# Sigmoid of a weighted sum over time, then a biased linear layer

A Trainium2 kernel in raw Bass, and a series of changes to it. Each change is traced through the code, then its result is given.

The kernel runs four stages, each taking half of the batch rows and half of the `S` columns, with explicit semaphores ordering the engines. The sync engine streams `x` into the five slots of `ring` and the six slots of `nat`; GpSimd weighs and sums the first four or six time steps in `nat`, and the tensor engine transposes the other tiles and those sums into the PSUM banks `xbank`, from which the vector engine accumulates into `acc`. The scalar engine applies the sigmoid, and `h` and `W2` are each split into a rounded high part and a low remainder. The tensor engine forms each output from high-high, high-low and low-high matmuls in two `pbank` banks, interleaved with the transposes by the step schedule in `STRETCHES`; the last four outputs are formed after the transposes, in `xbank` banks. A "keep" stage's outputs are copied into `y` by the scalar engine, the following "last" stage's are added by the vector engine, and the finished tiles are stored by DMA.

## The reference

~~~python
import numpy as np
import jax
import jax.numpy as jnp
def _softmax(x, axis=-1):
    return jax.nn.softmax(x, axis=axis)
def _gelu(x):
    return jax.nn.gelu(x, approximate=True)
def _silu(x):
    return jax.nn.silu(x)
def _sigmoid(x):
    return jax.nn.sigmoid(x)
def _layernorm(x, axis=-1, eps=1e-05):
    m = jnp.mean(x, axis=axis, keepdims=True)
    v = jnp.var(x, axis=axis, keepdims=True)
    return (x - m) / jnp.sqrt(v + eps)
def _scatter_add(tgt, idx, src, axis=0):
    return tgt.at[idx].add(src)
def _segment_sum(src, seg, n):
    return jax.ops.segment_sum(src, seg, n)
kernel_name = 'mk_rec_standalone_d1_rec_r8_17ae1a'
def setup_inputs(seed: int=0):
    np.random.seed(seed)
    _w = jnp.asarray
    def _rec_inputs():
        import jax
        import jax.numpy as jnp
        _rk = jax.random.key(seed)
        r_x = -0.000104943 + 0.999951 * jax.random.normal(jax.random.fold_in(_rk, 1), (1024, 24, 1024), jnp.float32)
        return r_x
    r_x = _rec_inputs()
    def _L0_rec_setup():
        import jax, jax.numpy as jnp
        import numpy as np
        B = 1024
        T = 24
        S = 1024
        key = jax.random.key(seed)
        k1, k2, k3, k4, k5 = jax.random.split(key, 5)
        x = jax.random.normal(k1, (B, T, S), dtype=jnp.float32)
        W1 = jax.random.normal(k2, (S, T), dtype=jnp.float32) * (1.0 / np.sqrt(T))
        b1 = jax.random.normal(k3, (S,), dtype=jnp.float32) * 0.01
        W2 = jax.random.normal(k4, (S, S), dtype=jnp.float32) * (1.0 / np.sqrt(S))
        b2 = jax.random.normal(k5, (S,), dtype=jnp.float32) * 0.01
        return {'x': x, 'W1': W1, 'b1': b1, 'W2': W2, 'b2': b2}
    _L0_rec_all = _L0_rec_setup()
    _L0_rec_in = {k: v for k, v in _L0_rec_all.items() if k in ('W1', 'b1', 'W2', 'b2')}
    del _L0_rec_all
    return {'r_x': r_x, 'L0_rec_W1': _L0_rec_in['W1'], 'L0_rec_b1': _L0_rec_in['b1'], 'L0_rec_W2': _L0_rec_in['W2'], 'L0_rec_b2': _L0_rec_in['b2']}
def reference(r_x, L0_rec_W1, L0_rec_b1, L0_rec_W2, L0_rec_b2):
    import jax
    import jax.numpy as jnp
    def _L0_rec_ref(x, W1, b1, W2, b2):
        import jax, jax.numpy as jnp
        import numpy as np
        B = 1024
        T = 24
        S = 1024
        h = jax.nn.sigmoid(jnp.einsum('bts,st->bs', x, W1) + b1)
        return h @ W2.T + b2
    y = _L0_rec_ref(r_x, L0_rec_W1, L0_rec_b1, L0_rec_W2, L0_rec_b2)
    return y
_drawn_inputs = setup_inputs
def setup_inputs(seed=0):
    import zlib
    import numpy as np
    out = dict(_drawn_inputs(seed))
    spreads = {}
    factors = {'L0_rec_b1': 8.0, 'L0_rec_b2': 3.149}
    for name, (base, spread) in spreads.items():
        noise = np.random.default_rng([zlib.crc32(name.encode()), seed]).standard_normal(out[name].shape)
        drawn = base * np.exp(spread * noise) if base else spread * noise
        out[name] = jnp.asarray(drawn.astype(out[name].dtype))
    for name, factor in factors.items():
        out[name] = (out[name] * factor).astype(out[name].dtype)
    return out
~~~

## The kernel

This version passes the check below.

~~~python
from contextlib import ExitStack
import concourse.bass as bass
from concourse import mybir
F32 = mybir.dt.float32
F32R = mybir.dt.float32r
ALU = mybir.AluOpType
ACT = mybir.ActivationFunctionType
P = 128
BANK = 512
STAGES = (
    (0, 0, 4, 0, (2, 3, 5, 7, 9, 11, 13, 15, 17, 18), "keep"),
    (0, 4, 6, 0, (0, 2, 3, 5, 6, 8, 9, 11, 12, 14, 15, 17), "last"),
    (4, 0, 6, 6, (0, 2, 3, 5, 6, 8, 9, 11, 12, 14, 18, 20, 21, 23), "keep"),
    (4, 4, 6, 10, (1, 3, 4, 6, 7, 9, 11, 13), "last"),
)
CUT = 2
NC = 4
def rec_kernel(nc, x, W1, b1, W2, b2, out):
    B, T, S = x.shape
    O = W2.shape[0]
    JT = BANK // P
    SC = S // P
    OH = O // BANK
    NS = len(STAGES)
    LAST = NS - 1
    RING = 5
    NATS = 6
    XBANKS = 6
    REST = 12
    assert (B, T, S, O) == (2 * BANK, 24, 1024, 1024)
    pools = [s[2] for s in STAGES]
    splits = [s[3] for s in STAGES]
    fate = [s[5] for s in STAGES]
    NK0, NK = pools[0], max(pools)
    HALF = JT // 2
    halves = [[(0, CUT), (CUT, JT - CUT)] if r else [(0, JT)] for r in splits]
    loads = [[(t, 0, JT) for t in range(pools[i], T - splits[i])] for i in range(NS)]
    for i in range(NS):
        loads[i] += [(t, *half) for half in halves[i] for t in range(T - splits[i], T) if splits[i]]
    units = []
    for i in range(NS):
        order = []
        for t, row, n in loads[i]:
            if t == T - 2:
                order += [("n", 0, c, row, n) for c in range(NC)]
            order += [("x", t, c, row, n) for c in range(NC)]
        units.append(order)
    first_unit = [sum(len(o) for o in units[:i]) for i in range(NS)]
    UNITS = sum(len(o) for o in units)
    sums = [[(c, *half) for half in halves[i] for c in range(NC)] for i in range(NS)]
    sums[LAST] = [(c, 0, CUT) for c in range(NC)] + [(c, j, 1) for j in range(CUT, JT) for c in range(NC)]
    first_sum = [sum(len(o) for o in sums[:i]) for i in range(NS)]
    TAIL = NC
    OUTS = OH * JT
    kept_at = [OUTS * sum(f == "keep" for f in fate[:i]) for i in range(NS)]
    added_at = [OUTS * sum(f != "keep" for f in fate[:i]) for i in range(NS)]
    SUBS = JT // min(CUT, JT - CUT)
    held, use_end, signals = {}, [], {}
    for i in range(NS):
        for v, (t, row, n) in enumerate(loads[i]):
            if v and n < JT and loads[i][v - 1][2] == n and held[i, loads[i][v - 1][0], loads[i][v - 1][1]][1] + 2 <= JT // n:
                sub = held[i, loads[i][v - 1][0], loads[i][v - 1][1]][1] + 1
            else:
                use_end.append(0)
                sub = 0
            use = len(use_end) - 1
            signals[use % RING, sub] = signals.get((use % RING, sub), 0) + 16
            held[i, t, row] = (use, sub, signals[use % RING, sub])
            use_end[use] = first_unit[i] + units[i].index(("x", t, NC - 1, row, n))
    parts = [(i, k, f) for i in range(NS) for k in range(pools[i]) for f in range(2)]
    first_part = [2 * sum(pools[:i]) for i in range(NS)]
    def sum_turned(i, f):
        return first_unit[i] + max(v for v, u in enumerate(units[i])
                                   if u[0] == "n" and u[3] < (f + 1) * HALF and u[3] + u[4] > f * HALF) + 1
    def sums_made(m):
        return m + 1 - 2 * (parts[m][0] + 1)
    def sum_end(i, p):
        c, row, n = sums[i][p]
        return first_unit[i] + max(v for v, u in enumerate(units[i]) if u[2] == c and u[3] <= row < u[3] + u[4]) + 1
    def sum_of(i, c, j):
        return max(p for p, (sc, row, n) in enumerate(sums[i]) if sc == c and row <= j < row + n)
    def unit_before(i, v):
        c, row, n = units[i][v][2:]
        same = [w for w in range(v) if units[i][w][2] == c and units[i][w][3] < row + n and units[i][w][3] + units[i][w][4] > row]
        return same[-1] if same else None
    x_v = x.rearrange("(j p) t s -> p j t s", p=P)
    out_v = out.rearrange("(j p) o -> p j o", p=P)
    w2_v = W2.rearrange("(h j p) s -> h p j s", p=P, j=JT)
    with ExitStack() as ctx:
        def sb(name, shape, dt=F32):
            return ctx.enter_context(nc.sbuf_tensor(name, shape, dt))
        def sem(name):
            return ctx.enter_context(nc.semaphore(name))
        ring = sb("ring", [P, RING, JT, BANK])
        nat = sb("nat", [P, NATS, HALF, BANK])
        w_hi = sb("w_hi", [P, SC, O], F32R)
        w_lo = sb("w_lo", [P, SC, O], F32R)
        y = sb("y", [P, JT, O])
        acc = sb("acc", [P, NC, BANK])
        h = sb("h", [P, NC, BANK])
        h_hi = sb("h_hi", [P, NC, BANK], F32R)
        h_lo = sb("h_lo", [P, NC, BANK], F32R)
        w1all = sb("w1all", [P, NK, S])
        b2x = sb("b2x", [P, O], F32R)
        ones = sb("ones", [P, P], F32R)
        w1 = sb("w1", [P, SC * T])
        b1row = sb("b1row", [SC, P])
        b1col = sb("b1col", [P, SC])
        ident = sb("ident", [P, P])
        xbank = [ctx.enter_context(nc.psum_tensor(f"xbank{n}", [P, BANK], F32)) for n in range(XBANKS)]
        pbank = [ctx.enter_context(nc.psum_tensor(f"pbank{n}", [P, BANK], F32)) for n in range(2)]
        x_loaded = [[sem(f"x_loaded{n}_{k}") for k in range(SUBS)] for n in range(RING)]
        nat_loaded = [sem(f"nat_loaded{n}") for n in range(NATS)]
        w2_loaded = [sem(f"w2_loaded{n}") for n in range(OH)]
        w1_loaded = sem("w1_loaded")
        b1_loaded = sem("b1_loaded")
        b2_loaded = sem("b2_loaded")
        b2_zeroed = sem("b2_zeroed")
        b2_rounded = sem("b2_rounded")
        b2_ready = sem("b2_ready")
        ones_ready = sem("ones_ready")
        ident_zeroed = sem("ident_zeroed")
        ident_ready = sem("ident_ready")
        set_turned = sem("set_turned")
        set_kept = sem("set_kept")
        w2_turned = sem("w2_turned")
        w_hi_ready = sem("w_hi_ready")
        w_lo_ready = sem("w_lo_ready")
        unit_turned = sem("unit_turned")
        unit_added = sem("unit_added")
        nat_weighed = sem("nat_weighed")
        nat_added = sem("nat_added")
        h_ready = sem("h_ready")
        h_hi_ready = sem("h_hi_ready")
        h_lo_ready = sem("h_lo_ready")
        tail_hi = sem("tail_hi")
        tail_lo = sem("tail_lo")
        out_summed = sem("out_summed")
        part_kept = sem("part_kept")
        y_added = sem("y_added")
        group_stored = [sem(f"group_stored{n}") for n in range(2)]
        stored = sem("stored")
        block = ctx.enter_context(nc.Block())
        def out_half(n):
            j, oh = divmod(n, OH)
            return j, slice(oh * BANK, (oh + 1) * BANK)
        def steps_of(i):
            return 3 * NC + (fate[i] == "keep")
        def part_end(i):
            return first_unit[i] + max(v for v, u in enumerate(units[i]) if u[3] == 0) + 1
        AHEAD = 16
        LATE = 8
        HEAD = OH * CUT * steps_of(LAST)
        STRETCHES = (
            (OUTS * steps_of(0), first_unit[1] + 2 * NC, first_unit[1] + len(units[1]) * 4 // 5),
            (OUTS * steps_of(1), first_unit[2] + 2 * NC, part_end(2) + NC),
            (AHEAD, part_end(2) + 2 * NC, first_unit[3]),
            (OUTS * steps_of(2) - AHEAD - LATE, first_unit[3], part_end(3)),
            (LATE, part_end(3), part_end(3) + 2 * NC),
            (HEAD - REST, part_end(3) + 2 * NC, UNITS),
        )
        tiles_to = [0]
        for order in units:
            for unit in order:
                tiles_to.append(tiles_to[-1] + unit[4])
        def steps_due(u):
            due = 0
            for steps, a, b in STRETCHES:
                if u >= a:
                    due += -(-steps * (tiles_to[min(u + 1, b)] - tiles_to[a]) // (tiles_to[b] - tiles_to[a]))
            return due
        def steps_to(outs):
            return sum(steps_of(g // OUTS) for g in range(outs))
        def out_end(g):
            i, n = divmod(g, OUTS)
            if any(n == OH * row for row, _ in halves[i]):
                return steps_to(g + 1) + 2 * NC + (fate[i] == "keep")
            return steps_to(g + 1)
        def outs_due(u):
            return sum(out_end(g) <= steps_due(u) for g in range((NS - 1) * OUTS + OH * CUT))
        EARLY, SETN = 1 + NK0, 1 + 2 * NK
        SETS = {4 + q: q for q in range(EARLY)}
        SETS.update({38 + 2 * q: EARLY + q for q in range(SETN - EARLY)})
        ROWS = [(0, k) for k in range(NK0)] + [(1, k) for k in range(NK)] + [(0, k) for k in range(NK0, NK)]
        W2S = {14 + 3 * m if m < SC else 58 + 3 * (m - SC): m for m in range(OH * SC)}
        @block.sync
        def _(sp):
            sp.dma_start(w1[:, :].rearrange("p (c t) -> p c t", t=T),
                         W1.rearrange("(c p) t -> p c t", p=P)).then_inc(w1_loaded, 16)
            m = 0
            for i, (j0, c0, _, _, places, _) in enumerate(STAGES):
                for at, (t, row, n) in enumerate(loads[i]):
                    if at in places:
                        s, k, f = parts[m]
                        if m >= NATS and parts[m - NATS][1] < pools[parts[m - NATS][0]] - 1:
                            sp.wait_ge(nat_added, sums_made(m - NATS + 2))
                        elif m >= NATS:
                            sp.wait_ge(unit_turned, sum_turned(parts[m - NATS][0], parts[m - NATS][2]))
                        sj, sc = STAGES[s][0] + HALF * f, STAGES[s][1]
                        sp.dma_start(nat[:, m % NATS, :, :],
                                     x_v[:, sj:sj + HALF, k, sc * P:(sc + NC) * P]).then_inc(nat_loaded[m % NATS], 16)
                        m += 1
                    use, sub, _ = held[i, t, row]
                    if use >= RING and sub == 0:
                        sp.wait_ge(unit_turned, use_end[use - RING] + 1)
                    sp.dma_start(ring[:, use % RING, sub * n:(sub + 1) * n, :],
                                 x_v[:, j0 + row:j0 + row + n, t, c0 * P:(c0 + NC) * P]).then_inc(x_loaded[use % RING][sub], 16)
                    if i == 0 and at == 1:
                        sp.dma_start(y[:, :, :], w2_v[0]).then_inc(w2_loaded[0], 16)
                    if i == 0 and at == 13:
                        sp.wait_ge(w2_turned, SC)
                        sp.dma_start(y[:, :, :], w2_v[1]).then_inc(w2_loaded[1], 16)
            for n in range(OUTS):
                j, cols = out_half(n)
                sp.wait_ge(y_added, added_at[LAST] + n + 1)
                sp.dma_start(out_v[:, JT + j, cols], y[:, j, cols]).then_inc(stored, 16)
            sp.wait_ge(stored, 16 * OUTS)
            sp.wait_ge(group_stored[0], 32)
            sp.wait_ge(group_stored[1], 32)
        @block.tensor
        def _(pe):
            def turn_unit(i, v):
                u = first_unit[i] + v
                kind, t, c, row, n = units[i][v]
                if u >= XBANKS:
                    pe.wait_ge(unit_added, u + 1 - XBANKS)
                end = first_part[i] + 2 * pools[i]
                if kind == "x":
                    use, sub, value = held[i, t, row]
                    if c == 0:
                        pe.wait_ge(x_loaded[use % RING][sub], value)
                elif c == 0:
                    pe.wait_ge(nat_added, sums_made(end - 2 + (row + n - 1) // HALF))
                for a in range(n):
                    if kind == "x":
                        tile = ring[:, use % RING, sub * n + a, c * P:(c + 1) * P]
                    else:
                        tile = nat[:, (end - 2 + (row + a) // HALF) % NATS, (row + a) % HALF, c * P:(c + 1) * P]
                    mm = pe.transpose(xbank[u % XBANKS][:, a * P:(a + 1) * P], tile, ident[:, :])
                mm.then_inc(unit_turned, 1)
            def turn_set(q):
                if q == EARLY:
                    pe.wait_ge(w_lo_ready, SC)
                elif q >= 2:
                    pe.wait_ge(set_kept, q - 1)
                if q == 0:
                    pe.wait_ge(b1_loaded, 16)
                    pe.transpose(pbank[0][:, 0:SC], b1row[:, :], ident[0:SC, 0:SC]).then_inc(set_turned, 1)
                    return
                if q == 1:
                    pe.wait_ge(w1_loaded, 16)
                half, k = ROWS[q - 1]
                for a in range(4):
                    row = w1[:, bass.ds((half * 4 + a) * T + k, 1)].to_broadcast([P, P])
                    mm = pe.transpose(pbank[q % 2][:, a * P:(a + 1) * P], row, ident[:, :])
                mm.then_inc(set_turned, 1)
            def turn_w2(m):
                n, c = divmod(m, SC)
                if c == 0:
                    pe.wait_ge(w2_loaded[n], 16)
                    pe.wait_ge(set_kept, (EARLY, SETN)[n])
                if m >= 2:
                    pe.wait_ge(w_lo_ready, m - 1)
                for j in range(JT):
                    mm = pe.transpose(pbank[m % 2][:, j * P:(j + 1) * P], y[:, j, c * P:(c + 1) * P], ident[:, :])
                mm.then_inc(w2_turned, 1)
            def product_step(step):
                i = max(s for s in range(NS) if steps_to(OUTS * s) <= step)
                per, bias = steps_of(i), int(fate[i] == "keep")
                half = max(r for r, (row, _) in enumerate(halves[i]) if steps_to(OUTS * i) + OH * row * per <= step)
                row = halves[i][half][0]
                k = step - steps_to(OUTS * i) - OH * row * per
                high = 2 * NC + bias
                n, r = divmod(k, per)
                if k < 2 * high:
                    n, r = divmod(k, high)
                elif k < 2 * per:
                    n, r = (k - 2 * high) // NC, high + (k - 2 * high) % NC
                first = n == 0
                n += OH * row
                j, cols = out_half(n)
                if r == 0:
                    if i == 0 and n == 0:
                        pe.wait_ge(w_lo_ready, OH * SC)
                        pe.wait_ge(b2_ready, 1)
                        pe.wait_ge(ones_ready, 1)
                    back, at = divmod(OUTS * i + n - 2, OUTS)
                    if back >= 0 and fate[back] == "keep":
                        pe.wait_ge(part_kept, kept_at[back] + at + 1)
                    if back >= 0 and fate[back] != "keep":
                        pe.wait_ge(y_added, added_at[back] + at + 1)
                rows = slice(j * P, (j + 1) * P)
                if r < bias:
                    pe.matmul(pbank[n % 2][:, :], ones[:, :], b2x[:, cols], start=True, stop=False)
                    return
                if r < high:
                    c, a, w = (r - bias) // 2, h_hi, (w_hi, w_lo)[(r - bias) % 2]
                    if first:
                        pe.wait_ge(h_hi_ready, first_sum[i] + sum_of(i, c, j) + 1)
                else:
                    c, a, w = r - high, h_lo, w_hi
                    if first:
                        pe.wait_ge(h_lo_ready, first_sum[i] + sum_of(i, c, j) + 1)
                mm = pe.matmul(pbank[n % 2][:, :], a[:, c, rows], w[:, STAGES[i][1] + c, cols],
                               start=r == 0, stop=r == per - 1)
                if r == per - 1:
                    mm.then_inc(out_summed, 1)
            pe.wait_ge(ident_ready, 1)
            for i in range(NS):
                for v in range(len(units[i])):
                    turn_unit(i, v)
                    if i == 0 and v in SETS:
                        turn_set(SETS[v])
                    if i == 0 and v in W2S:
                        turn_w2(W2S[v])
                    for step in range(steps_due(first_unit[i] + v - 1), steps_due(first_unit[i] + v)):
                        product_step(step)
            for step in range(steps_due(UNITS - 1), steps_to(OUTS * LAST + OH * CUT)):
                product_step(step)
            for n in range(OH * CUT, OUTS):
                j, cols = out_half(n)
                bank = xbank[(UNITS + n - OH * CUT) % XBANKS]
                pe.wait_ge(unit_added, UNITS - XBANKS + n - OH * CUT + 1)
                for c in range(NC):
                    if n % OH == 0:
                        pe.wait_ge(tail_lo, sum_of(LAST, c, j) - TAIL + 1)
                    for k, (a, w) in enumerate(((h_hi, w_hi), (h_hi, w_lo), (h_lo, w_hi))):
                        mm = pe.matmul(bank[:, :], a[:, c, j * P:(j + 1) * P], w[:, STAGES[LAST][1] + c, cols],
                                       start=c == 0 and k == 0, stop=c == NC - 1 and k == 2)
                mm.then_inc(out_summed, 1)
        @block.vector
        def _(dve):
            def add_unit(i, v):
                u = first_unit[i] + v
                kind, t, c, row, n = units[i][v]
                bank, total = xbank[u % XBANKS][:, :n * P], acc[:, c, row * P:(row + n) * P]
                weight = w1[:, bass.ds((STAGES[i][1] + c) * T + t, 1)]
                dve.wait_ge(unit_turned, u + 1)
                before = unit_before(i, v)
                if before is None:
                    if i > 0:
                        dve.wait_ge(h_ready, first_sum[i - 1] + sum_of(i - 1, c, JT - 1) + 1)
                    nc.vector.tensor_scalar(total, bank, weight, None, ALU.mult).then_inc(unit_added, 1)
                    return
                dve.wait_ge(unit_added, first_unit[i] + before + 1)
                if kind == "n":
                    nc.vector.tensor_tensor(total, bank, total, ALU.add).then_inc(unit_added, 1)
                else:
                    nc.vector.scalar_tensor_tensor(out=total, in0=bank, scalar=weight, in1=total,
                                                   op0=ALU.mult, op1=ALU.add).then_inc(unit_added, 1)
            def split_w2(m):
                n, c = divmod(m, SC)
                cols = slice(n * BANK, (n + 1) * BANK)
                dve.wait_ge(w_hi_ready, m + 1)
                nc.vector.tensor_tensor(w_lo[:, c, cols], pbank[m % 2][:, :], w_hi[:, c, cols].bitcast(F32),
                                        ALU.subtract).then_inc(w_lo_ready, 1)
            def low_part(i, p):
                c, row, n = sums[i][p]
                rows = slice(row * P, (row + n) * P)
                dve.wait_ge(h_hi_ready, first_sum[i] + p + 1)
                nc.vector.tensor_tensor(h_lo[:, c, rows], h[:, c, rows], h_hi[:, c, rows].bitcast(F32),
                                        ALU.subtract).then_inc(h_lo_ready, 1)
            lows = {}
            for i in range(NS):
                if splits[i]:
                    lows.update({part_end(i) + NC + 2 * c: (i, c) for c in range(NC)})
                if i < LAST:
                    lows.update({first_unit[i + 1] + NC + 2 * c: (i, len(sums[i]) - NC + c) for c in range(NC)})
            def add_out(i, n, bank):
                j, cols = out_half(n)
                dve.wait_ge(out_summed, OUTS * i + n + 1)
                dve.wait_ge(part_kept, kept_at[i - 1] + n + 1)
                nc.vector.tensor_tensor(y[:, j, cols], bank[:, :], y[:, j, cols], ALU.add).then_inc(y_added, 1)
            dve.wait_ge(w1_loaded, 16)
            for i in range(NS):
                for v in range(len(units[i])):
                    u = first_unit[i] + v
                    add_unit(i, v)
                    if i == 0 and v - 2 in W2S:
                        split_w2(W2S[v - 2])
                    if u in lows:
                        low_part(*lows[u])
                    for g in range(outs_due(u - 2), outs_due(u - 1)):
                        if fate[g // OUTS] != "keep":
                            add_out(g // OUTS, g % OUTS, pbank[g % 2])
            for p in range(TAIL, len(sums[LAST])):
                c, j, _ = sums[LAST][p]
                rows = slice(j * P, (j + 1) * P)
                dve.wait_ge(h_ready, first_sum[LAST] + p + 1)
                nc.vector.tensor_copy(h_hi[:, c, rows], h[:, c, rows]).then_inc(tail_hi, 1)
                dve.wait_ge(tail_hi, p - TAIL + 1)
                nc.vector.tensor_tensor(h_lo[:, c, rows], h[:, c, rows], h_hi[:, c, rows].bitcast(F32),
                                        ALU.subtract).then_inc(tail_lo, 1)
            for g in range(outs_due(UNITS - 2), OUTS * LAST + OH * CUT):
                add_out(LAST, g - OUTS * LAST, pbank[g % 2])
            for n in range(OH * CUT, OUTS):
                add_out(LAST, n, xbank[(UNITS + n - OH * CUT) % XBANKS])
        @block.scalar
        def _(act):
            act.dma_start(b1row[:, :], b1.rearrange("(c p) -> c p", p=P)).then_inc(b1_loaded, 16)
            for p in (0, 32):
                act.dma_start(h[p:p + 1, 0:OH, :], b2.rearrange("(a h n) -> a h n", a=1, n=BANK)).then_inc(b2_loaded, 16)
            def keep_set(q):
                act.wait_ge(set_turned, q + 1)
                if q == 0:
                    nc.scalar.copy(b1col[:, :], pbank[0][:, 0:SC]).then_inc(set_kept, 1)
                    return
                half, k = ROWS[q - 1]
                nc.scalar.copy(w1all[:, k, half * BANK:(half + 1) * BANK], pbank[q % 2][:, :]).then_inc(set_kept, 1)
            def high_w2(m):
                n, c = divmod(m, SC)
                act.wait_ge(w2_turned, m + 1)
                nc.scalar.copy(w_hi[:, c, n * BANK:(n + 1) * BANK], pbank[m % 2][:, :]).then_inc(w_hi_ready, 1)
            act.wait_ge(b2_loaded, 32)
            act.wait_ge(b2_zeroed, 1)
            for p in (0, 32):
                nc.scalar.copy(b2x[p:p + 1, :].rearrange("a (h n) -> a h n", n=BANK),
                               h[p:p + 1, 0:OH, :]).then_inc(b2_rounded, 1)
            for q in range(EARLY):
                keep_set(q)
            for m in range(SC):
                high_w2(m)
            for q in range(EARLY, SETN):
                keep_set(q)
            for m in range(SC, OH * SC):
                high_w2(m)
            def keep_out(i, n):
                j, cols = out_half(n)
                if i == 2 and n == 0:
                    act.wait_ge(group_stored[0], 32)
                if i == 2 and n == OUTS // 2:
                    act.wait_ge(group_stored[1], 32)
                act.wait_ge(out_summed, OUTS * i + n + 1)
                nc.scalar.copy(y[:, j, cols], pbank[n % 2][:, :]).then_inc(part_kept, 1)
            def store_tile(j):
                act.wait_ge(y_added, OH * (j + 1))
                act.dma_start(out_v[:, j, :], y[:, j, :]).then_inc(group_stored[j // 2], 16)
            def sigmoid(i, p):
                c, row, n = sums[i][p]
                rows = slice(row * P, (row + n) * P)
                act.wait_ge(unit_added, sum_end(i, p))
                nc.scalar.activation(h[:, c, rows], acc[:, c, rows], ACT.Sigmoid,
                                     bias=b1col[:, bass.ds(STAGES[i][1] + c, 1)]).then_inc(h_ready, 1)
                if i < LAST or p < TAIL:
                    act.wait_ge(h_ready, first_sum[i] + p + 1)
                    nc.scalar.copy(h_hi[:, c, rows], h[:, c, rows]).then_inc(h_hi_ready, 1)
            act.wait_ge(set_kept, 1)
            act.wait_ge(b2_ready, 1)
            kept = 0
            for i in range(NS):
                for half, (row, n) in enumerate(halves[i]):
                    if i == 2 and half == 0:
                        store_tile(0)
                        store_tile(1)
                    if i == 3 and half == 0:
                        store_tile(2)
                        store_tile(3)
                    part = [p for p, s in enumerate(sums[i]) if row <= s[1] < row + n]
                    outs = outs_due(sum_end(i, part[0]) - 1)
                    for g in range(kept, outs):
                        if fate[g // OUTS] == "keep":
                            keep_out(g // OUTS, g % OUTS)
                    kept = outs
                    if i > 0:
                        act.wait_ge(h_lo_ready, min(first_sum[i], first_sum[LAST]))
                        act.wait_ge(out_summed, OUTS * (i - 1) + OH * (row + n))
                    for p in part:
                        sigmoid(i, p)
        @block.gpsimd
        def _(pool):
            nc.gpsimd.memset(ident[:, :], 0.0).then_inc(ident_zeroed, 1)
            pool.wait_ge(ident_zeroed, 1)
            nc.gpsimd.affine_select(out=ident[:, :], in_=ident[:, :], compare_op=ALU.not_equal, fill=1.0, base=0,
                                    pattern=[[-1, P]], channel_multiplier=1).then_inc(ident_ready, 1)
            nc.gpsimd.memset(b2x[:, :].bitcast(F32), 0.0).then_inc(b2_zeroed, 1)
            nc.gpsimd.memset(ones[:, :].bitcast(F32), 1.0).then_inc(ones_ready, 1)
            pool.wait_ge(ones_ready, 1)
            pool.wait_ge(b2_zeroed, 1)
            pool.wait_ge(b2_rounded, 2)
            low = b2x[32:33, :].rearrange("a (h n) -> a h n", n=BANK)
            nc.gpsimd.tensor_tensor(low, h[32:33, 0:OH, :], low.bitcast(F32), ALU.subtract).then_inc(b2_ready, 1)
            pool.wait_ge(b2_ready, 1)
            def weigh(m):
                i, k, f = parts[m]
                c0 = STAGES[i][1]
                row = w1all[:, k, c0 * P:(c0 + NC) * P].unsqueeze(1).to_broadcast([P, HALF, NC * P])
                slot = nat[:, m % NATS, :, :]
                pool.wait_ge(nat_loaded[m % NATS], 16 * (m // NATS + 1))
                if k == 0 and f == 0 and i < 3:
                    pool.wait_ge(set_kept, (EARLY, EARLY + NK, SETN)[i])
                nc.gpsimd.tensor_tensor(slot, slot, row, ALU.mult).then_inc(nat_weighed, 1)
            def add_sum(m):
                k = parts[m][1]
                slot = nat[:, m % NATS, :, :]
                pool.wait_ge(nat_weighed, m + 1)
                if k > 1:
                    pool.wait_ge(nat_added, sums_made(m - 2))
                nc.gpsimd.tensor_tensor(slot, slot, nat[:, (m - 2) % NATS, :, :], ALU.add).then_inc(nat_added, 1)
            for m, (_, k, _) in enumerate(parts):
                weigh(m)
                if k > 0:
                    add_sum(m)
_INS = ["r_x", "L0_rec_W1", "L0_rec_b1", "L0_rec_W2", "L0_rec_b2"]
def kernel(**inputs):
    import numpy as np
    import concourse.bacc as bacc
    from concourse.bass_utils import run_bass_kernel_spmd as run
    nc = bacc.Bacc("TRN2", target_bir_lowering=False, num_devices=1)
    arrays, args = {}, []
    for name in _INS:
        a = np.ascontiguousarray(inputs[name])
        arrays[f"in_{name}"] = a
        args.append(nc.dram_tensor(f"in_{name}", a.shape, mybir.dt.from_np(a.dtype), kind="ExternalInput").ap())
    rows, cols = inputs["r_x"].shape[0], inputs["L0_rec_W2"].shape[0]
    args.append(nc.dram_tensor("out_y", (rows, cols), F32, kind="ExternalOutput").ap())
    rec_kernel(nc, *args)
    r = run(nc, [arrays], core_ids=[0])
    return r.results[0]["out_y"]
~~~

## The check

Each version is built for the chip and then run in the instruction-level simulator with its race detector on. The run must end, and the outputs must be finite and agree with the reference within bounds. A version can fail by a data race (a PSUM bank conflict among them), a semaphore race, a deadlock, NaN or inf, wrong values, a read of memory that it has not written, or a refusal by the build. The simulator fills memory that was never written with NaN and refuses most reads of bytes that still belong to an earlier tile.

## Change 1, to the kernel above

~~~diff
--- before.py
+++ after.py
@@ -148,6 +148,7 @@
             return 3 * NC + (fate[i] == "keep")
         def part_end(i):
             return first_unit[i] + max(v for v, u in enumerate(units[i]) if u[3] == 0) + 1
+        FIRST = OUTS * steps_of(0) + OUTS * steps_of(1)
         AHEAD = 16
         LATE = 8
         HEAD = OH * CUT * steps_of(LAST)
@@ -295,11 +296,11 @@
                     return
                 if r < high:
                     c, a, w = (r - bias) // 2, h_hi, (w_hi, w_lo)[(r - bias) % 2]
-                    if first:
+                    if n % (OH * CUT) == 0:
                         pe.wait_ge(h_hi_ready, first_sum[i] + sum_of(i, c, j) + 1)
                 else:
                     c, a, w = r - high, h_lo, w_hi
-                    if first:
+                    if n % (OH * CUT) == 0:
                         pe.wait_ge(h_lo_ready, first_sum[i] + sum_of(i, c, j) + 1)
                 mm = pe.matmul(pbank[n % 2][:, :], a[:, c, rows], w[:, STAGES[i][1] + c, cols],
                                start=r == 0, stop=r == per - 1)
@@ -323,8 +324,10 @@
                 pe.wait_ge(unit_added, UNITS - XBANKS + n - OH * CUT + 1)
                 for c in range(NC):
                     if n % OH == 0:
-                        pe.wait_ge(tail_lo, sum_of(LAST, c, j) - TAIL + 1)
+                        pe.wait_ge(tail_hi, sum_of(LAST, c, j) - TAIL + 1)
                     for k, (a, w) in enumerate(((h_hi, w_hi), (h_hi, w_lo), (h_lo, w_hi))):
+                        if n % OH == 0 and k == 2:
+                            pe.wait_ge(tail_lo, sum_of(LAST, c, j) - TAIL + 1)
                         mm = pe.matmul(bank[:, :], a[:, c, j * P:(j + 1) * P], w[:, STAGES[LAST][1] + c, cols],
                                        start=c == 0 and k == 0, stop=c == NC - 1 and k == 2)
                 mm.then_inc(out_summed, 1)
~~~

The change adds an unused-looking constant `FIRST`, keys the `h_hi_ready` and `h_lo_ready` waits in `product_step` to `n % (OH * CUT) == 0`, and splits the tail's `tail_lo` wait into `tail_hi` and `tail_lo`. Two things are to be checked: whether every half's first reads of `h_hi` and `h_lo` in `product_step` are still covered, and whether each tail matmul follows the copy or subtract it reads.

`product_step` sets `first = n == 0` before `n += OH * row`, so the old test marked the first output of each half. `OH * CUT` is 4. In stages 2 and 3 the halves start at rows 0 and 2, with first outputs `n` = 0 and 4, exactly those that the new test picks. Stages 0 and 1 have one half, `(0, 4)`: `n` = 0 waits, and `n` = 4 waits again on the same sum `(c, 0, 4)`, a value already reached. The other outputs follow in the tensor engine's program, and its matmuls run in program order. The first reads are covered.

In the tail, the vector engine copies each sum into `h_hi` with one `tail_hi`, then subtracts into `h_lo` with one `tail_lo`. `sum_of` gives 4 + `c` for row 2 and 8 + `c` for row 3, so both waits ask for `c` + 1 or `c` + 5, that block's own increment. `k` = 0 and 1 read only `h_hi`; `k` = 2 reads `h_lo` after `tail_lo`. Outputs 5 and 7 reuse the rows of 4 and 6. Eight increments of each semaphore meet the largest wait, 8, and nothing reads `FIRST`.

Verdict: it passes the check.

Result: the version passed the check.

## Change 2, to the kernel above

~~~diff
--- before.py
+++ after.py
@@ -399,7 +399,7 @@
         def _(act):
             act.dma_start(b1row[:, :], b1.rearrange("(c p) -> c p", p=P)).then_inc(b1_loaded, 16)
             for p in (0, 32):
-                act.dma_start(h[p:p + 1, 0:OH, :], b2.rearrange("(a h n) -> a h n", a=1, n=BANK)).then_inc(b2_loaded, 16)
+                act.dma_start(nat[p:p + 1, NATS - 1, :, :], b2.rearrange("(a h n) -> a h n", a=1, n=BANK)).then_inc(b2_loaded, 16)
             def keep_set(q):
                 act.wait_ge(set_turned, q + 1)
                 if q == 0:
@@ -415,7 +415,7 @@
             act.wait_ge(b2_zeroed, 1)
             for p in (0, 32):
                 nc.scalar.copy(b2x[p:p + 1, :].rearrange("a (h n) -> a h n", n=BANK),
-                               h[p:p + 1, 0:OH, :]).then_inc(b2_rounded, 1)
+                               nat[p:p + 1, NATS - 1, :, :]).then_inc(b2_rounded, 1)
             for q in range(EARLY):
                 keep_set(q)
             for m in range(SC):
~~~

The change lands the two copies of `b2` in slot `NATS - 1` of `nat` instead of in `h`, and makes the scalar engine's copies into `b2x` read them there. Two things are to be checked: whether every reader of the staged `b2`, including the `tensor_tensor` into `low`, reads where it landed, and whether the first part load into that `nat` slot is ordered after those reads.

The two DMAs write partitions 0 and 32 of `nat` slot 5, and the scalar engine waits for `b2_loaded` at 32 before copying them into `b2x`. A third reader sits on GpSimd: `nc.gpsimd.tensor_tensor(low, h[32:33, 0:OH, :], low.bitcast(F32), ALU.subtract)` still names `h`. The one remaining writer of `h` is `sigmoid`, and the scalar engine holds at `act.wait_ge(b2_ready, 1)` before the first of those. `b2_ready` is raised by this very subtract, so partition 32 of `h` is unwritten when it is read.

Slot 5 is first loaded for part 5, at `at` = 11. No `m >= NATS` wait applies, but the sync engine has already waited for `unit_turned` at `use_end[5] + 1` = 24. The tensor engine gets there past `turn_set(2)`, which needs `set_kept` at 1 from `keep_set(0)`. That copy stands behind both `b2x` copies in a queue that the Trainium skill's page "PSUM — Partial Sum Buffer" calls strict FIFO. This place holds.

The subtract reads memory that nothing has written; a chip would build the bias's low part from leftover bytes.

Verdict: it reads memory that it has not written, or goes out of bounds.

Result: the version read memory that it had not written, or went out of bounds.

~~~text
RuntimeError: Attempt to read data for sbuf tensor h (id: 12) accessed memory that's uninitialized
~~~

## Change 3, to the kernel above

~~~diff
--- before.py
+++ after.py
@@ -148,6 +148,7 @@
             return 3 * NC + (fate[i] == "keep")
         def part_end(i):
             return first_unit[i] + max(v for v, u in enumerate(units[i]) if u[3] == 0) + 1
+        FIRST = OUTS * steps_of(0) + OUTS * steps_of(1)
         AHEAD = 16
         LATE = 8
         HEAD = OH * CUT * steps_of(LAST)
@@ -169,15 +170,13 @@
                 if u >= a:
                     due += -(-steps * (tiles_to[min(u + 1, b)] - tiles_to[a]) // (tiles_to[b] - tiles_to[a]))
             return due
+        def outs_due(u):
+            due, outs = steps_due(u), 0
+            while outs < (NS - 1) * OUTS + OH * CUT and steps_to(outs + 1) <= due:
+                outs += 1
+            return outs
         def steps_to(outs):
             return sum(steps_of(g // OUTS) for g in range(outs))
-        def out_end(g):
-            i, n = divmod(g, OUTS)
-            if any(n == OH * row for row, _ in halves[i]):
-                return steps_to(g + 1) + 2 * NC + (fate[i] == "keep")
-            return steps_to(g + 1)
-        def outs_due(u):
-            return sum(out_end(g) <= steps_due(u) for g in range((NS - 1) * OUTS + OH * CUT))
         EARLY, SETN = 1 + NK0, 1 + 2 * NK
         SETS = {4 + q: q for q in range(EARLY)}
         SETS.update({38 + 2 * q: EARLY + q for q in range(SETN - EARLY)})
~~~

The change adds a constant `FIRST`, removes `out_end`, and makes `outs_due` count an output once `steps_to(outs + 1)` steps are due. Two things are to be checked: whether each `out_summed` value awaited by `add_out` can be reached without a later `unit_added` or `h_lo_ready` from the vector engine, and whether each one awaited by `keep_out` can be reached without a later `sigmoid`.

`product_step` interleaves the first two outputs of a half. In stage 3, `per` = 12 and `high` = 8: eight high steps for each of `n` = 0 and 1, then four low steps for `n` = 0, whose last matmul is thus `k` = 19. `steps_to(24)` is 304, making that step 323, yet the new `outs_due` counts this output at 316 steps. From unit 348 the last stretch gives one step per unit, `steps_due(u)` = u - 43. So after unit 360, with `unit_added` at 361, the vector engine enters `add_out(3, 0)` and waits for `out_summed` at 25. Step 323 follows unit 367, whose `turn_unit` waits for `unit_added` at 367 + 1 - 6 = 362. That increment is unit 361's, behind the blocked `add_out`. The circle is closed.

On the scalar engine, `steps_due(260)` = 214 now covers `steps_to(17)` = 213, so `keep_out(2, 0)` precedes the second-half sigmoids of stage 2. Its last step, 221, follows unit 267. The vector engine stops at unit 264 for `h_ready` with 264 added, which admits units through 269. That wait is met; the vector engine's is not.

Verdict: it deadlocks.

Result: the version deadlocked.

~~~text
DeadlockException: Deadlock detected!
simulate(): machine quiescent with 19 timeline(s) still parked — deadlock:
  core 0 I-2540: parked on DeviceAcquire { device: Engine { engine: PE, component: WAIT_STAGE }, role: OTHER, parts: DeviceParts { mask: 65535, mode: 0 } }
  core 0 I-2540: parked on SemWait { wait: SyncWait { sync_type: semaphore, id: 133, ant_name: Some("unit_added"), wait_mode: sem_ge_imm, wait_value: Some(362), wait_reg: None }, receive_overhead_ns: 29 }
  core 0 I-2541: parked on DeviceAcquire { device: Engine { engine: PE, component: WAIT_STAGE }, role: OTHER, parts: DeviceParts { mask: 65535, mode: 0 } }
  core 0 I-2543: parked on DeviceAcquire { device: Engine { engine: PE, component: WAIT_STAGE }, role: OTHER, parts: DeviceParts { mask: 65535, mode: 0 } }
[cut]
~~~
